# A change to a kernel

A Trainium2 kernel in raw Bass. Each change is traced through the code before it is run; then its result is given, and at the end why.

## The inputs

From the reference program:

~~~python
kernel_name = 'mk_gnn_resnorm_d2_gnn_r32_baa2d3'
~~~

The reference program's inputs, by name, type and shape:

~~~text
x: float32 [3125, 128]
src: int32 [100000]
dst: int32 [100000]
edge_attr_16: float32 [100000, 16]
edge_attr_16_n2: float32 [100000, 16]
L0_gnn_Wq: float32 [128, 64]
L0_gnn_Wang_k: float32 [128, 16]
L0_gnn_Wlin_k: float32 [128, 64]
L0_gnn_W1k: float32 [16, 64]
L0_gnn_b1k: float32 [64]
L0_gnn_W2k: float32 [64, 64]
L0_gnn_Wang_v: float32 [128, 16]
L0_gnn_Wlin_v: float32 [128, 128]
L0_gnn_W1v: float32 [16, 64]
L0_gnn_b1v: float32 [64]
L0_gnn_W2v: float32 [64, 128]
L0_gnn_Wdot: float32 [8, 8]
L0_gnn_Wout: float32 [128, 128]
L1_gnn_W1: float32 [3, 128, 128]
L1_gnn_b1: float32 [3, 128]
L1_gnn_W2: float32 [3, 128, 128]
L1_gnn_b2: float32 [3, 128]
L1_gnn_gamma: float32 [3, 128]
L1_gnn_beta: float32 [3, 128]
~~~

## The kernel

This version passes the check below. Parts that the changes do not touch are left out, as marked.

~~~python
from contextlib import ExitStack
import concourse.bass as bass
from concourse import mybir
F32 = mybir.dt.float32
F16 = mybir.dt.float16
I32 = mybir.dt.int32
BF16 = mybir.dt.bfloat16
ALU = mybir.AluOpType
ACT = mybir.ActivationFunctionType
AX_X = mybir.AxisListType.X
def gnn(nc, x, src, dst, edge_attr, edge_sh, Wq, Wang_k, Wlin_k, W1k, b1k, W2k, Wang_v, Wlin_v, W1v, b1v, W2v,
        Wdot, Wout, L_W1, L_b1, L_W2, L_b2, L_gamma, L_beta, out):
    N, D = x.shape
    E = src.shape[0]
    A = edge_attr.shape[1]
    HID = W1k.shape[1]
    DK = W2k.shape[1]
    HD = Wdot.shape[0]
    H = DK // HD
    L = L_W1.shape[0]
    P = 125
    NB = N // P
    T = E // P
    G = 4
    GE = G * P
    IT = E // (2 * GE)
    CH = 16
    CG = -(-E // (GE * CH))
    CE = CG * GE
    CHH = CH * H
# ... lines 31 to 34 left out
    BUF = 10000
    PIECES = [(0, 4), (4, 7), (7, 10), (10, 13)]
    NC = E // GE
    JA = 2
    GA = JA * P
    NCA = E // GA
    WA = 10
    NWA = -(-N // WA)
    SA = NCA + NWA - 1
    RB = NC + NB - 1
    SB = -(-RB // 16) * 16
    SK = (8, 4)
    QA, QB = SA // SK[0], SB // SK[1]
    PW = NB * WA
    GW = 500 // WA
    NPAIR = SA // 2
# ... lines 51 to 56 stand in the diff
    NV = 8
    BIG = -1.0e30
    V1 = D // H + 1
    W = H * V1
    NG = [(g, min(4, NB - g)) for g in range(0, NB, 4)]
    assert N == NB * P and E == IT * 2 * GE and SA == SK[0] * QA and TWO % 2 == 0 and CHH == 128 and CE == CUT * DE and PIECES[-1][1] == CG and GW * WA == 4 * P
    ctx = ExitStack()
    with ctx:
        def sb(name, shape, dt=F32):
            return ctx.enter_context(nc.sbuf_tensor(name, shape, dt))
        def sem(name):
            return ctx.enter_context(nc.semaphore(name))
# ... lines 69 to 72 left out
        pens = dram("pens", (3, CH * CE + 8), BF16)
        v_table = dram("v_table", (NC, 128, G * W))
        walk_dram = dram("walk_dram", (2, 2, SA), I32)
        DUMMY = 4
        adj = dram("adj", (128, NWA + DUMMY, PW), BF16)
        adj_res = dram("adj_res", (128, NWA + DUMMY, PW), BF16)
# ... lines 79 to 104 left out
        start_row = [sb("startA_row", [1, NCA]), sb("startB_row", [1, NC])]
        step_f, c_f, w_f, wn_f, w_min, c_i, w_i = ([sb(f"{name}{k}", [q, SK[k]], dt) for k, q in enumerate((QA, QB))]
                                                   for name, dt in (("step_f", F32), ("c_f", F32), ("w_f", F32), ("wn_f", F32),
                                                                    ("w_min", F32), ("c_i", I32), ("w_i", I32)))
        walkA = sb("walkA", [1, SA], I32)
        goal = sb("goal", [1, SA], I32)
        walkB = sb("walkB", [1, 2, SB], I32)
        keep = sb("keep", [P, SA])
        loA = sb("loA", [P, SA, JA])
        pairA = sb("pairA", [P, SA, JA])
        dstB = sb("dstB", [P, SB, G])
        flag_f = sb("flag_f", [1, 2])
        flag_i = sb("flag_i", [1, 2], I32)
        flag_col = sb("flag_col", [100, 1])
# ... lines 119 to 125 stand in the diff
        qk = sb("qk", [P, G, DK])
        part_alpha = sb("part_alpha", [P, G * H])
        rad = sb("rad", [P, 2, G, DK + D])
        alpha_mem = sb("alpha_em", [128, CH * CG * G * H])
        alpha_em = alpha_mem[0:P, :]
        W_src, W_rest = (alpha_em[0:A, c:c + 3 * D].rearrange("a (m f) -> a m f", m=3) for c in (5000, 5000 + 3 * D))
        W_parts = alpha_em[0:A, 5000 + 6 * D:5000 + 6 * D + 9 * D // 2].bitcast(BF16).rearrange("a (t m f) -> a t m f", t=3, m=3)
        bufA = sb("bufA", [128, BUF])
# ... lines 134 to 139 left out
        yk, yv, hidT = (bufA[:, k * 2 * GE:(k + 1) * 2 * GE].rearrange("p (q e) -> p q e", q=2) for k in range(3))
        kt = bufA[0:P, 3000:3000 + RING * G * DK].rearrange("p (r j k) -> p r j k", r=RING, j=G)
        v_mem = bufP[:, 2 * 1280:2 * (1280 + 2 * G * W)].bitcast(F32)
        vo_rows = v_mem.rearrange("p (q e) -> p q e", q=2)
        vo = v_mem[0:P, :].rearrange("p (q j f) -> p q j f", q=2, j=G)
        keep_row, junk_row, late_row = (bufP[0:1, 4900 + 2 * SA * n:4900 + 2 * SA * (n + 1)].bitcast(F32) for n in range(3))
        q_now = bufP[:, 9600:9600 + 2 * QP * DK].rearrange("p (k c) -> p k c", k=2)
        al = bufA[:, 0:CE]
        run = bufR[:, 0:CE]
        pen = bufR[:, BUF - CE // 2 - 1:BUF].bitcast(BF16)[:, 0:CE + 1]
        not_first = bufA[:, CE:CE + CE // 2].bitcast(BF16)
        not_last = bufP[:, 0:CE]
        dst_pair = bufR[0:DP, 7850:7850 + DE + 1].bitcast(I32)
        dst_ends = sb("dst_ends", [DP, 2], I32)
        dst_ends_f = sb("dst_ends_f", [DP, 2])
        pen_rows = bufP[0:DP, 0:3 * DE].rearrange("p (w e) -> p w e", w=3)
        tmp = bufA[0:P, 0:NB * D]
        tmp2 = bufA[0:P, 2 * NB * D:3 * NB * D]
# ... lines 158 to 160 left out
        ohl = bufR[0:P, 0:500].bitcast(BF16).rearrange("p (k t j c) -> p k t j c", k=2, t=2, j=JA)
        ohp = bufR[0:P, 500:1500].bitcast(BF16).rearrange("p (k t j c) -> p k t j c", k=2, t=2, j=JA)
        dl = bufR[:, 1500:2000].bitcast(BF16).rearrange("p (k e) -> p k e", k=2)
        ohT = bufR[0:P, 2000:2500].bitcast(BF16).rearrange("p (k e) -> p k e", k=2)
        cnt = bufR[0:P, 2500:3500].rearrange("p (k t c) -> p k t c", k=2, t=2)
        cnt_bf_rows = bufR[:, 3500:4000].bitcast(BF16).rearrange("p (k t c) -> p k t c", k=2, t=2)
        cnt_bf = cnt_bf_rows[0:P]
        cnt_res_rows = bufR[:, 4000:4500].bitcast(BF16).rearrange("p (k t c) -> p k t c", k=2, t=2)
        cnt_res = cnt_res_rows[0:P]
        sT = bufR[0:TERMS * A, 4500:5500].bitcast(BF16).rearrange("p (q w e) -> p q w e", q=2, w=2)
        es_parts = bufP[0:P, 0:4 * G * TERMS * A].rearrange("p (q r t a) -> p q r t a", q=2, r=2 * G, t=TERMS)
        es_rest = bufP[0:P, 4 * G * TERMS * A:4 * G * TERMS * A + 8 * G * A].bitcast(F32).rearrange("p (q r a) -> p q r a", q=2, r=2 * G)
# ... lines 173 to 193 left out
        bank = [ctx.enter_context(nc.psum_tensor(f"bank{i}", [128, 512], F32)) for i in range(8)]
        turned = bank[1][0:TERMS * A, :].bitcast(BF16)[:, 0:2 * G * PW_T].rearrange("p (r e) -> p r e", r=2 * G)
# ... lines 196 to 200 left out
        s_ident0, s_ident, s_iota, s_identb = (sem(n) for n in ("s_ident0", "s_ident", "s_iota", "s_identb"))
        s_zero, s_weights, s_node_weights, s_x_loaded, s_first_dst = (sem(n) for n in ("s_zero", "s_weights", "s_node_weights", "s_x_loaded", "s_first_dst"))
        s_chain, s_pad = sem("s_chain"), sem("s_pad")
        s_start, s_startB, s_steps, s_rows = (sem(n) for n in ("s_start", "s_startB", "s_steps", "s_rows"))
        s_rowsF, s_tabT, s_tab, s_walk_st, s_walk = (sem(n) for n in ("s_rowsF", "s_tabT", "s_tab", "s_walk_st", "s_walk"))
        s_keepr, s_keepT, s_goal = (sem(n) for n in ("s_keepr", "s_keepT", "s_goal"))
# ... lines 207 to 214 stand in the diff
        s_sTc, s_xTc, s_hidc, s_radc = (sem(n) for n in ("s_sTc", "s_xTc", "s_hidc", "s_radc"))
        s_gated, s_values, s_k, s_qk, s_alpha = (sem(n) for n in ("s_gated", "s_values", "s_k", "s_qk", "s_alpha"))
        s_cnt0, s_marked, s_counted, s_taken, s_narrowed, s_dropped = (sem(n) for n in ("s_cnt0", "s_marked", "s_counted", "s_taken", "s_narrowed", "s_dropped"))
        s_adj_st, s_adj_res_st = ([sem(f"{n}{k}") for k in range(2)] for n in ("s_adj_st", "s_adj_res_st"))
        s_afree = sem("s_afree")
        s_dpair0, s_dpair, s_pen_rows, s_pen_st, s_pen, s_not_first, s_not_last = (sem(n) for n in ("s_dpair0", "s_dpair", "s_pen_rows", "s_pen_st", "s_pen", "s_not_first", "s_not_last"))
        s_relaid, s_alT, s_alc, s_ala = (sem(n) for n in ("s_relaid", "s_alT", "s_alc", "s_ala"))
        s_endsd, s_endT, s_carT, s_rowE = (sem(n) for n in ("s_endsd", "s_endT", "s_carT", "s_rowE"))
        s_sub, s_exp, s_eT, s_eTc, s_eTa = (sem(n) for n in ("s_sub", "s_exp", "s_eT", "s_eTc", "s_eTa"))
        s_values_ld = [sem(f"s_values_ld{u}") for u in range(NV)]
        s_onehot, s_weighted, s_product, s_summed = (sem(n) for n in ("s_onehot", "s_weighted", "s_product", "s_summed"))
        s_divided, s_nfT, s_nfc, s_ready = (sem(n) for n in ("s_divided", "s_nfT", "s_nfc", "s_ready"))
        s_adj_ld = [sem(f"s_adj_ld{k}") for k in range(2)]
        s_main, s_adj_res_ld, s_aggregated, s_h = (sem(n) for n in ("s_main", "s_adj_res_ld", "s_aggregated", "s_h"))
        s_high, s_rest, s_mid, s_parts = (sem(n) for n in ("s_high", "s_rest", "s_mid", "s_parts"))
        s_mlp1, s_mlp1c, s_mlp2, s_mlp2c = (sem(n) for n in ("s_mlp1", "s_mlp1c", "s_mlp2", "s_mlp2c"))
        s_stats, s_var, s_root, s_normed, s_backT, s_back = (sem(n) for n in ("s_stats", "s_var", "s_root", "s_normed", "s_backT", "s_back"))
        s_out = sem("s_out")
        def done(g):
            return g + 3
# ... lines 235 to 242 left out
        def one_pair(i, q):
            return [(2 * i + q + TWO, q, i + TWO // 2)]
# ... lines 245 to 256 left out
        def _(sp):
# ... lines 258 to 268 left out
            with nc.allow_non_contiguous_dma(reason="one value for each part of a row"):
# ... lines 270 to 272 left out
                for u in range(CUT):
                    sp.dma_start(dst_ends[u:DP - CUT:CUT, :], whole_rows[:, 0:CE:CE - 1]).then_inc(s_dpair, 16)
                sp.dma_start(dst_ends[DP - CUT:DP, 0:1], dst[E // CE * CE:E // CE * CE + 1].partition_broadcast(CUT)).then_inc(s_dpair, 16)
            loads = [(Wq_sb[:, :], Wq), (Wlk[:, :], Wlin_k), (Wlv[:, :], Wlin_v),
                     (W_src[:, 0, 0:HID], W1k), (W_src[:, 0, HID:], W1v), (W2c[0:HID, 0:DK], W2k), (W2c[HID:, DK:], W2v),
                     (b1c[0:HID, :], b1k.rearrange("(a b) -> a b", b=1)),
                     (b1c[HID:, :], b1v.rearrange("(a b) -> a b", b=1)),
                     (Wang_sb[:, 0, :], Wang_k), (Wang_sb[:, 1, :], Wang_v)]
# ... lines 281 to 286 stand in the diff
                    for w, tab in enumerate((c_i[k], w_i[k])):
                        sp.dma_start(walk_dram[k, w, 0:SK[k] * q].rearrange("(k q) -> q k", k=SK[k]), tab[:, :]).then_inc(s_walk_st, 16)
                sp.wait_ge(s_walk_st, 64)
                sp.dma_start(walkA[:, :], walk_dram[0, 1:2, :]).then_inc(s_walk, 16)
                sp.dma_start(walkB[:, 0, :], walk_dram[1, 0:1, 0:SB]).then_inc(s_walk, 16)
                sp.dma_start(walkB[:, 1, :], walk_dram[1, 1:2, 0:SB]).then_inc(s_walk, 16)
# ... lines 293 to 298 left out
            for t in range(TERMS):
                sp.dma_start(W_st[t * A:(t + 1) * A, :, :], W_parts[:, W_PART[t], :, :]).then_inc(s_wst, 16)
            sp.wait_ge(s_pen_rows, 1)
            with nc.allow_non_contiguous_dma(reason="a single value behind the rows"):
                sp.dma_start(pens[:, 0:DP * DE].rearrange("w (p e) -> p w e", e=DE), pen_rows).then_inc(s_pen_st, 16)
                sp.dma_start(pens[0:1, DP * DE:DP * DE + 1], pen_rows[DP - 1:DP, 1, 0:1]).then_inc(s_pen_st, 16)
            sp.wait_ge(s_qnc, len(range(0, NB, 8)) + 1)
# ... lines 306 to 321 stand in the diff
                b = sp.value_load(walkB[0:1, 1, bass.ds(s, 1)], min_val=0, max_val=NB - 1)
                sp.dma_start(q_now[:, k, :], q_table[bass.ds(b, 1)][0]).then_inc(s_q_now[k], 16)
            over_sp = {}
            def put(n, k, t):
                w = sp.value_load(goal[0:1, bass.ds(n, 1)], min_val=0, max_val=NWA + DUMMY - 1)
                sp.dma_start(adj[:, bass.ds(w, 1), :].rearrange("p o c -> p (o c)"), cnt_bf_rows[:, k, t, :]).then_inc(s_adj_st[k], 16)
            def put_rest(n, k, t):
                w = sp.value_load(goal[0:1, bass.ds(n, 1)], min_val=0, max_val=NWA + DUMMY - 1)
                sp.dma_start(adj_res[:, bass.ds(w, 1), :].rearrange("p o c -> p (o c)"), cnt_res_rows[:, k, t, :]).then_inc(s_adj_res_st[k], 16)
            def puts(m, k):
                sp.wait_ge(s_narrowed, m + 3)
                sp.sem_inc(s_pad, 1)
                for t in range(2):
                    put(2 * m + t, k, t)
                with sp.If(over_sp["reg"]):
                    sp.wait_ge(s_dropped, m + 1)
                    sp.sem_inc(s_pad, 1)
                    for t in range(2):
# ... lines 340 to 357 stand in the diff
            for q in range(2):
                load_dl(0, q)
            sp.wait_ge(s_qst, 16)
            sp.wait_ge(s_pen_st, 32)
            def load_row(tile, w, r, n, landed):
                sp.dma_start(tile[r * H:(r + 1) * H, 0:n], pens[w, r * CE:r * CE + n].partition_broadcast(H)).then_inc(landed, 16)
            for r in range(CH):
                load_row(pen, 0, r, CE + 1, s_pen)
            sp.wait_ge(s_goal, 1)
            load_q(0, 0)
            sp.wait_ge(s_flag, 1)
            over_sp["reg"] = sp.value_load(flag_i[0:1, 0:1], min_val=0, max_val=1)
            sp.wait_ge(s_cnt0, 1)
# ... lines 371 to 398 stand in the diff
                for q in range(2):
                    slot(i, q, two_pairs(2 * i + q - 1))
            slot(TWO // 2, 0, two_pairs(TWO - 1))
            slot(TWO // 2, 1, one_pair(TWO // 2, 0))
            with sp.Fori(TWO // 2 + 1, IT - 2) as i:
                slot(i, 0, one_pair(i - 1, 1))
                slot(i, 1, one_pair(i, 0))
# ... lines 406 to 413 stand in the diff
            with sp.If(over_sp["reg"]):
                for k in range(2):
# ... lines 416 to 432 stand in the diff
                for u in range(0, NV, 2):
                    c = sp.value_load(walkB[0:1, 0, bass.ds(NV * i + u, 1)], min_val=0, max_val=NC - 1)
                    sp.wait_ge(s_weighted, NV * i + u + 1)
                    sp.sem_inc(s_pad, 1)
                    sp.dma_start(v_ring[:, u, :], v_table[bass.ds(c, 1)][0]).then_inc(s_values_ld[u], 16)
            def residue(n):
                w0, nw = NA[n % NGRP]
                with sp.If(over):
                    sp.wait_ge(s_main, n + 1)
                    sp.dma_start(adj_sb[n % 2][:, 0:nw, :], adj_res[:, w0:w0 + nw, :]).then_inc(s_adj_res_ld, 16)
                sp.sem_inc(s_pad, 1)
            for n, (l, d) in enumerate(LG):
# ... lines 445 to 447 left out
                elif n == 0:
                    sp.wait_ge(s_summed, SB + 4)
                else:
                    sp.wait_ge(s_ready, 1)
                sp.dma_start(adj_sb[n % 2][:, 0:nw, :], adj[:, w0:w0 + nw, :]).then_inc(s_adj_ld[n % 2], 16)
# ... lines 453 to 460 left out
        def _(pool):
# ... lines 462 to 494 left out
            with pool.Fori(0, SB // NV) as i:
                for u in range(NV):
# ... lines 497 to 500 left out
                    pool.tensor_tensor(gs[:, u % 4, :, :].rearrange("p j (h v) -> p j h v", h=H),
                                       v_ring[0:P, u, :].rearrange("p (j h v) -> p j h v", j=G, h=H),
                                       e.unsqueeze(3).to_broadcast([P, G, H, V1]), ALU.mult).then_inc(s_weighted, 1)
        @block.scalar
        def _(act):
            for s in (s_sTc, s_xTc, s_hidc, s_radc):
                act.sem_inc(s, 2)
            act.wait_ge(s_wangT, 1)
            act.copy(W_src[:, 1:3, :], bank[7][0:A, 0:2 * D].rearrange("p (w f) -> p w f", w=2)).then_inc(s_wang, 1)
            for k, (g, m) in enumerate(NG):
                act.wait_ge(s_xnT, k + 1)
                act.copy(fT[:, g * P:(g + m) * P], bank[k % 2][:, 0:m * P]).then_inc(s_xn, 1)
            for k, (g, m) in enumerate(NG):
# ... lines 514 to 522 stand in the diff
                act.wait_ge(s_turned, done(g))
                act.wait_ge(s_gated, two_ago(g))
                act.copy(xT[:, q, :], bank[0][:, 0:GE]).then_inc(s_xTc, 1)
                act.wait_ge(s_hidden, two_ago(g))
                act.copy(sT[:, q, :, :].rearrange("p w (j e) -> p (w j) e", j=G), turned[:, :, 0:P]).then_inc(s_sTc, 1)
            def part1(i, q, g):
# ... lines 529 to 535 stand in the diff
                         es_rest[:, q, :, :].unsqueeze(2).to_broadcast([P, 2 * G, 2, A])).then_inc(s_part2, 1)
            def relu(g, q):
                act.wait_ge(s_hidden, done(g))
                act.wait_ge(s_edges, two_ago(g))
                act.activation(hidT[:, q, :], bank[1][:, 0:GE], ACT.Relu, bias=b1c[:, 0:1]).then_inc(s_hidc, 1)
            def rads(g, q):
                act.wait_ge(s_edges, done(g))
                act.wait_ge(s_values, two_ago(g))
                for b in range(2):
                    r = act.copy(rad[:, q, 2 * b:2 * b + 2, :], pair_bank(b)[:, :, 0:DK + D])
# ... lines 546 to 551 stand in the diff
                act.copy(cnt_bf[:, k, :, :], cnt[:, k, :, :]).then_inc(s_narrowed, 1)
            def slot(i, q, pairs):
                g = 2 * i + q
# ... lines 555 to 559 left out
                for m, k, seen in pairs:
                    narrow(m, k, seen)
                if within(g + 3):
                    part2(1 - q, g + 3)
# ... lines 564 to 575 stand in the diff
            part2(0, 2)
            slot(0, 0, [])
            slot(0, 1, two_pairs(0))
            with act.Fori(1, TWO // 2) as i:
# ... lines 580 to 582 left out
            slot(TWO // 2, 1, one_pair(TWO // 2, 0))
            with act.Fori(TWO // 2 + 1, IT - 2) as i:
                slot(i, 0, one_pair(i - 1, 1))
                slot(i, 1, one_pair(i, 0))
            for i in (IT - 2, IT - 1):
                slot(i, 0, one_pair(i - 1, 1))
# ... lines 589 to 594 stand in the diff
                         bank[1][:, 0:GE].rearrange("c (j p) -> c j p", j=G)).then_inc(s_ala, 1)
            def weights(a, b):
                for k in range(a, b):
                    if k % 2 == 1:
                        act.wait_ge(s_eT, k + 1)
                        act.copy(by_row(alpha_em)[:, k], bank[5][0:P, :].rearrange("p (j r h) -> p j r h", j=G, r=CH)).then_inc(s_eTa, 1)
# ... lines 601 to 606 left out
            with act.Fori(0, SB // NV) as i:
                for u in range(1, NV, 2):
                    c = act.value_load(walkB[0:1, 0, bass.ds(NV * i + u, 1)], min_val=0, max_val=NC - 1)
                    act.wait_ge(s_weighted, NV * i + u + 1)
                    act.sem_inc(s_pad, 1)
                    act.dma_start(v_ring[:, u, :], v_table[bass.ds(c, 1)][0]).then_inc(s_values_ld[u], 16)
# ... lines 613 to 647 left out
        def _(pe):
# ... lines 649 to 660 left out
            for w in range(2):
                mm = pe.transpose(bank[7][0:A, w * D:(w + 1) * D], Wang_sb[:, w, :], ident[:, :])
            mm.then_inc(s_wangT, 1)
            pe.wait_ge(s_x_loaded, 16)
            for k, (g, m) in enumerate(NG):
                if k >= 2:
                    pe.wait_ge(s_xn, k - 1)
                for b in range(m):
                    mm = pe.transpose(bank[k % 2][:, b * P:(b + 1) * P], x_nm[:, g + b, :], ident[0:P, 0:P])
# ... lines 670 to 677 left out
            for k, g in enumerate(range(0, NB, 8)):
                if k >= 1:
                    pe.wait_ge(s_qnc, k)
                for b in range(g, min(g + 8, NB)):
                    mm = pe.matmul(bank[4][0:P, (b - g) * DK:(b - g + 1) * DK], lhsT=h1T[0:DK, b * P:(b + 1) * P],
# ... lines 683 to 687 left out
            for tab, q, js in ((dlA, QA, JA), (srcR, QA, JA), (dstRB, QB, G)):
                pe.wait_ge(s_rowsF, 1 if q == QA else 2)
                for k in range(SK[q == QB]):
                    if n >= 2:
                        pe.wait_ge(s_tab, n - 1)
                    for j in range(js):
                        edges_j = slice(j * P, (j + 1) * P) if js == JA else slice(j, GE, G)
                        mm = pe.transpose(bank[6 + n % 2][0:P, j * q:(j + 1) * q], tab[:, k, edges_j], ident[0:q, 0:q])
                    mm.then_inc(s_tabT, 1)
# ... lines 697 to 699 left out
            for h in range(2):
                mm = pe.matmul(bank[6 + h][0:P, 0:SA // 2], lhsT=ones[:, 0:P], rhs=keep_row[:, h * (SA // 2):(h + 1) * (SA // 2)], start=True, stop=True)
            mm.then_inc(s_keepT, 1)
            pe.wait_ge(s_goal, 1)
            def turn(i, q, g, first=False):
                pe.wait_ge(s_x_rows[q], 16 * G * i + 16 * G)
                pe.wait_ge(s_part3, g + 1)
                pe.wait_ge(s_xTc, one_ago(g))
                if not first:
                    pe.wait_ge(s_qk, g - 2)
# ... lines 710 to 716 stand in the diff
                mm.then_inc(s_turned, 1)
            def features(q, g):
                pe.wait_ge(s_sTc, done(g))
# ... lines 720 to 722 left out
                pe.wait_ge(s_hidc, one_ago(g))
                pe.matmul(bank[1][:, 0:GE], lhsT=W_st[:, 0, :], rhs=sT[:, q, 0, :], start=True, stop=True).then_inc(s_hidden, 1)
            def edges(q, g):
                pe.wait_ge(s_gated, done(g))
                pe.wait_ge(s_hidc, done(g))
                pe.wait_ge(s_values, one_ago(g))
                pe.wait_ge(s_radc, one_ago(g))
                for j in range(G):
# ... lines 731 to 733 left out
                    mm = pe.matmul(bank[6][0:P, j * D:(j + 1) * D], lhsT=yv[:, q, e], rhs=Wlv[:, :], start=True, stop=True)
                mm.then_inc(s_edges, 1)
            def count(m, k):
                pe.wait_ge(s_marked, m + 1)
                pe.wait_ge(s_taken, m + 2)
                for t in range(2):
                    for j in range(JA):
# ... lines 741 to 752 stand in the diff
                g = 2 * i + q
# ... lines 754 to 770 stand in the diff
            for q in range(2):
                slot(0, q, two_pairs(q))
            with pe.Fori(1, TWO // 2) as i:
                for q in range(2):
                    slot(i, q, two_pairs(2 * i + q))
            with pe.Fori(TWO // 2, IT - 2) as i:
                for q in range(2):
                    slot(i, q, one_pair(i, q))
# ... lines 779 to 788 stand in the diff
                    pe.wait_ge(s_ala if k % 2 else s_alc, k // 2)
                for j in range(G):
                    mm = pe.transpose(bank[k % 2][:, j * P:(j + 1) * P], relaid[:, k, j].rearrange("p r h -> p (r h)"), ident[0:P, 0:P])
                mm.then_inc(s_alT, 1)
            pe.wait_ge(s_endsd, 1)
            for w in range(4):
                mm = pe.transpose(bank[2][0:1, w * CHH:(w + 1) * CHH], ends[:, w:w + 1], ident[:, :])
            mm.then_inc(s_endT, 1)
            pe.wait_ge(s_rowE, 1)
            for w in range(2):
                mm = pe.matmul(bank[3][:, w:w + 1], lhsT=row_c[:, w, :], rhs=ones[:, 0:1], start=True, stop=True)
            mm.then_inc(s_carT, 1)
            for n, (a, b) in enumerate(PIECES):
                pe.wait_ge(s_exp, n + 1)
                for k in range(a, b):
                    if k >= 2:
                        pe.wait_ge(s_eTa if k % 2 else s_eTc, k // 2)
                    for j in range(G):
                        mm = pe.transpose(bank[4 + k % 2][0:P, j * CHH:(j + 1) * CHH], al[:, k * GE + j:(k + 1) * GE:G], ident[:, :])
                    mm.then_inc(s_eT, 1)
            with pe.Fori(0, SB // 4) as i:
                for u in range(4):
# ... lines 811 to 814 left out
                    for j in range(G):
                        mm = pe.matmul(bank[u][0:P, 0:W], lhsT=oh[:, u, j, :], rhs=gs[:, u, j, :], start=(j == 0), stop=(j == G - 1))
                    mm.then_inc(s_product, 1)
            pe.wait_ge(s_divided, 1)
            for k, (g, m) in enumerate(NG):
                if k >= 2:
                    pe.wait_ge(s_nfc, k - 1)
                for b in range(m):
                    mm = pe.transpose(bank[k % 2][:, b * P:(b + 1) * P], tmp[:, (g + b) * D:(g + b + 1) * D], ident[0:P, 0:P])
# ... lines 824 to 826 left out
            for k, (g, m) in enumerate(NG):
                if k >= 2:
                    pe.wait_ge(s_normed, k - 1)
                for b in range(m):
                    mm = pe.matmul(bank[2 + k % 2][0:P, b * D:(b + 1) * D], lhsT=fT[:, (g + b) * P:(g + b + 1) * P], rhs=Wout_sb[:, :],
# ... lines 832 to 834 left out
            for k, (g, m) in enumerate(NG):
                if k >= 2:
                    pe.wait_ge(s_nfc, NGRP + k - 1)
                for b in range(m):
                    mm = pe.transpose(bank[k % 2][:, b * P:(b + 1) * P], x_nm[:, g + b, :], ident[0:P, 0:P])
# ... lines 840 to 842 left out
            over = pe.value_load(flag_i[0:1, 0:1], min_val=0, max_val=1)
            def products(n, first):
# ... lines 845 to 847 left out
                for b in range(NB):
                    for w in range(3):
                        mm = pe.matmul(o, lhsT=parts[:, b, w, :], rhs=cols[:, b], start=first and b == 0 and w == 0,
# ... lines 851 to 868 left out
            for l in range(L):
# ... lines 870 to 887 left out
                for k, (g, m) in enumerate(NG):
# ... lines 889 to 893 left out
                    for b in range(m):
                        mm = pe.transpose(bank[6 + k % 2][0:P, b * D:(b + 1) * D], fT[:, (g + b) * P:(g + b + 1) * P], ident[:, :])
                    mm.then_inc(s_backT, 1)
        @block.vector
        def _(dve):
# ... lines 899 to 1013 left out
            dve.sem_inc(s_goal, 1)
            def gated(q, g):
                dve.wait_ge(s_xTc, done(g))
                dve.wait_ge(s_hidden, done(g))
                dve.wait_ge(s_edges, two_ago(g))
                dve.tensor_tensor(yk[:, q, :], xT[:, q, :], bank[2][:, 0:GE], ALU.mult)
                dve.tensor_tensor(yv[:, q, :], xT[:, q, :], bank[3][:, 0:GE], ALU.mult).then_inc(s_gated, 1)
            def finish(i, q, g):
                dve.wait_ge(s_radc, done(g))
                for b in range(2):
                    home = kt[:, bass.ds(g % RING, 1), 2 * b:2 * b + 2, :].rearrange("p o j k -> p (o j) k")
                    dve.tensor_tensor(home, rad[:, q, 2 * b:2 * b + 2, 0:DK], pair_bank(b)[:, :, DK + D:], ALU.mult).then_inc(s_k, 1)
                if not (isinstance(i, int) and i == 0):
                    dve.wait_ge(s_values_st[q], 16 * i)
                dve.tensor_tensor(vo[:, q, :, :].rearrange("p j (h v) -> p j h v", h=H)[:, :, :, 0:D // H],
                                  rad[:, q, :, DK:].rearrange("p j (h v) -> p j h v", h=H),
                                  bank[6][0:P, :].rearrange("p (j h v) -> p j h v", j=G, h=H), ALU.mult).then_inc(s_values, 1)
            def one_hot(i, q, s):
# ... lines 1032 to 1043 stand in the diff
                if not isinstance(s, int) or s >= 1:
                    dve.wait_ge(s_alpha, s)
                o = alpha_em[:, bass.ds(c * (G * H), G * H)]
                dve.tensor_tensor(o, o, part_alpha[:, :], ALU.add).then_inc(s_alpha, 1)
# ... lines 1048 to 1054 left out
            def take(m, k):
                dve.wait_ge(s_counted, m + 3)
                dve.wait_ge(s_narrowed, m + 1)
                dve.wait_ge(s_taken, m + 2)
                dve.scalar_tensor_tensor(out=cnt[:, k, 0, :], in0=cnt[:, 1 - k, 1, :], scalar=keep[:, bass.ds(2 * m, 1)],
                                         in1=bank[4][0:P, 0:PW], op0=ALU.mult, op1=ALU.add).then_inc(s_half, 1)
                dve.wait_ge(s_half, m + 1)
                dve.scalar_tensor_tensor(out=cnt[:, k, 1, :], in0=cnt[:, k, 0, :], scalar=keep[:, bass.ds(2 * m + 1, 1)],
                                         in1=bank[4][0:P, PW:2 * PW], op0=ALU.mult, op1=ALU.add).then_inc(s_taken, 1)
            def drop(pairs):
                with dve.If(over):
                    for m, k, seen in pairs:
                        dve.wait_ge(s_narrowed, m + 3)
                        dve.wait_ge(s_taken, m + 3)
                        dve.wait_ge(s_adj_res_st[k], 32 * seen + 16)
                        dve.tensor_tensor(cnt_res[:, k, :, :], cnt[:, k, :, :], cnt_bf[:, k, :, :], ALU.subtract).then_inc(s_dropped, 1)
                        dve.wait_ge(s_dropped, m + 1)
                        dve.sem_inc(s_pad, 1)
                dve.sem_inc(s_pad, 1)
            over = dve.value_load(flag_i[0:1, 0:1], min_val=0, max_val=1)
# ... lines 1075 to 1080 left out
            dve.memset(cnt, 0.0)
            dve.memset(cnt_bf_rows, 0.0)
            link(dve.memset(cnt_res_rows, 0.0))
# ... lines 1084 to 1090 stand in the diff
                dve.tensor_tensor(es_parts[:, q, :, 5, :], es_rest[:, q, :, :], es_parts[:, q, :, 3, :],
                                   ALU.subtract).then_inc(s_part3, 1)
            def slot(i, q, pairs, before):
# ... lines 1094 to 1097 left out
                    rest1(1 - q, g + 3)
                for m, k, seen in pairs:
                    mark(m, k)
# ... lines 1101 to 1113 stand in the diff
            gated(0, 0)
            rest1(0, 2)
            part3(0, 2)
            slot(0, 0, two_pairs(0), [])
            slot(0, 1, two_pairs(1), two_pairs(0))
            with dve.Fori(1, TWO // 2) as i:
                for q in range(2):
                    slot(i, q, two_pairs(2 * i + q), two_pairs(2 * i + q - 1))
            slot(TWO // 2, 0, one_pair(TWO // 2, 0), two_pairs(TWO - 1))
            slot(TWO // 2, 1, one_pair(TWO // 2, 1), one_pair(TWO // 2, 0))
            with dve.Fori(TWO // 2 + 1, IT - 2) as i:
                slot(i, 0, one_pair(i, 0), one_pair(i - 1, 1))
                slot(i, 1, one_pair(i, 1), one_pair(i, 0))
            for i in (IT - 2, IT - 1):
# ... lines 1128 to 1137 stand in the diff
                dve.wait_ge(s_values_st[q], 16 * IT)
            dve.wait_ge(s_counted, NPAIR + 2)
            for a, b in PIECES:
                dve.tensor_copy(relaid[:, a:b].rearrange("p k j r h -> p (k j) r h"),
                                alpha_em.rearrange("p (r t h) -> p t r h", r=CH, h=H)[:, a * G:b * G]).then_inc(s_relaid, 1)
# ... lines 1143 to 1147 left out
            dve.wait_ge(s_pen, 16 * CH)
# ... lines 1149 to 1155 left out
            dve.wait_ge(s_not_last, 16 * CH)
# ... lines 1157 to 1319 left out
~~~

## The check

Each version is built for the chip and then run in the instruction-level simulator with its race detector on. The run must end, and the outputs must be finite and agree with the reference within bounds. A version can fail by a data race, a semaphore race, a deadlock, NaN or inf, wrong values, a read of memory that it has not written, or a refusal by the build. The simulator fills memory that was never written with NaN and refuses most reads of bytes that still belong to an earlier tile. The race detector takes semaphore waits and drains, with what follows from them, as order. Queue order serves between TensorE's matmuls and transposes, except in the row-tile case below; on another engine it does not order a compute instruction's write after an earlier compute instruction's read, whatever the distance. It also counts as data races, when nothing orders them, two engines on one PSUM bank and 32-partition quadrant, reads included; two matmuls from different row tiles of one tiling mode into one bank and quadrant; and two Pool instructions in which different Q7 cores both read or both write the same 16 partitions, the cores being counted from each operand's start partition. A wait on an engine's compute instruction covers its earlier compute instructions. Most reads of SBUF or PSUM bytes last written under another tensor's name are refused, padding included.

## Change 1, to the kernel above

~~~diff
--- before.py
+++ after.py
@@ -51,6 +51,7 @@
     TWO = NPAIR - NC
     RING = 27
     QP = 3
+    IDX = [(2, 50), (50, 100), (100, 150), (150, NC)]
     TERMS = 6
     W_PART = (0, 1, 2, 0, 1, 0)
     PW_T = P + 1
@@ -119,7 +120,7 @@
         x_nm = sb("x_nm", [P, NB, D])
         idx_src = sb("idx_src", [P, NC * G], I32)
         idx_slot = sb("idx_slot", [P, 2, G], I32)
-        es = sb("es", [P, 2, G, 2, A])
+        es = sb("es", [P, 2, 2, G, A])
         xg = sb("xg", [P, 2 * G, D])
         iota_col_i = sb("iota_col_i", [128, 1], I32)
         iota_col = sb("iota_col", [128, 1])
@@ -207,8 +208,8 @@
         s_deg0, s_degrees, s_degT, s_flagT, s_flag = (sem(n) for n in ("s_deg0", "s_degrees", "s_degT", "s_flagT", "s_flag"))
         s_wangT, s_wang, s_wparts, s_wst = (sem(n) for n in ("s_wangT", "s_wang", "s_wparts", "s_wst"))
         s_xnT, s_xn, s_qT, s_qTc, s_qn, s_qnc, s_qst = (sem(n) for n in ("s_xnT", "s_xn", "s_qT", "s_qTc", "s_qn", "s_qnc", "s_qst"))
-        s_idx, s_attributes, s_x_rows, s_values_st, s_dl, s_q_now = ([sem(f"{n}{q}") for q in range(2)] for n in ("s_idx", "s_attributes", "s_x_rows", "s_values_st", "s_dl", "s_q_now"))
-        s_idx_x = sem("s_idx_x")
+        s_attributes, s_x_rows, s_values_st, s_dl, s_q_now = ([sem(f"{n}{q}") for q in range(2)] for n in ("s_attributes", "s_x_rows", "s_values_st", "s_dl", "s_q_now"))
+        s_idx_x, s_idx0, s_idx = sem("s_idx_x"), sem("s_idx0"), sem("s_idx")
         s_dl_rows, s_dl_st, s_ohT, s_q_edges, s_reduced, s_half = (sem(n) for n in ("s_dl_rows", "s_dl_st", "s_ohT", "s_q_edges", "s_reduced", "s_half"))
         s_part1, s_rest1, s_part2, s_part3 = (sem(n) for n in ("s_part1", "s_rest1", "s_part2", "s_part3"))
         s_turned, s_hidden, s_edges = (sem(n) for n in ("s_turned", "s_hidden", "s_edges"))
@@ -281,6 +282,11 @@
             loads += [(Wdot_bd[h * HD:(h + 1) * HD, h * HD:(h + 1) * HD], Wdot) for h in range(H)]
             for a, b in loads:
                 sp.dma_start(a, b).then_inc(s_weights, 16)
+            src_v = src.rearrange("(g p j) -> p g j", p=P, j=G)
+            rows_of = idx_src.rearrange("p (g j) -> p g j", j=G)
+            sp.dma_start(rows_of[:, 0:2, :], src_v[:, 0:2, :]).then_inc(s_idx0, 16)
+            for a, b in IDX:
+                sp.dma_start(rows_of[:, a:b, :], src_v[:, a:b, :]).then_inc(s_idx, 16)
             sp.wait_ge(s_steps, 1)
             with nc.allow_non_contiguous_dma(reason="two numbers for each step"):
                 for k, q in enumerate((QA, QB)):
@@ -306,16 +312,12 @@
             sp.dma_start(q_table.rearrange("b p c -> p b c"), q_rows).then_inc(s_qst, 16)
             sp.wait_ge(s_dl_rows, 1)
             sp.dma_start(local_dst.rearrange("(k q) (j p) -> q k j p", k=SK[1], j=G), dl_rows).then_inc(s_dl_st, 16)
-            src_v = src.rearrange("(i q p j) -> i q p j", p=P, q=2, j=G)
             dl_v = local_dst.rearrange("(i q) e -> i q e", q=2)
             ea_v = edge_attr.rearrange("(i q p j) a -> i q p j a", p=P, q=2, j=G)
             sh_v = edge_sh.rearrange("(i q p j) a -> i q p j a", p=P, q=2, j=G)
             v_v = v_table.rearrange("(i q) p f -> i q p f", q=2)
             def one(view, i):
                 return view[bass.ds(i, 1)] if not isinstance(i, int) else view[i:i + 1]
-            def load_idx(i, q):
-                at = bass.ds((2 * i + q) * G, G)
-                sp.dma_start(idx_src[:, at], one(src_v, i)[0, q]).then_inc(s_idx[q], 16)
             def load_dl(i, q):
                 sp.dma_start(dl[:, q, :], one(dl_v, i)[0, q].partition_broadcast(128)).then_inc(s_dl[q], 16)
             def load_q(s, k):
@@ -340,18 +342,15 @@
                         put_rest(2 * m + t, k, t)
                 sp.sem_inc(s_pad, 1)
             def load_es(i, q):
-                sp.dma_start(es[:, q, :, 0, :], one(ea_v, i)[0, q]).then_inc(s_attributes[q], 16)
-                sp.dma_start(es[:, q, :, 1, :], one(sh_v, i)[0, q]).then_inc(s_attributes[q], 16)
+                sp.dma_start(es[:, q, 0, :, :], one(ea_v, i)[0, q]).then_inc(s_attributes[q], 16)
+                sp.dma_start(es[:, q, 1, :, :], one(sh_v, i)[0, q]).then_inc(s_attributes[q], 16)
             def store(i, q):
                 sp.wait_ge(s_values, done(2 * i + q))
                 sp.sem_inc(s_pad, 1)
                 sp.dma_start(one(v_v, i)[0, q], vo_rows[:, q, :]).then_inc(s_values_st[q], 16)
             for q in range(2):
-                load_idx(0, q)
                 load_es(0, q)
             for q in range(2):
-                sp.wait_ge(s_idx[q], 16)
-                load_idx(1, q)
                 sp.wait_ge(s_rest1, q + 1)
                 load_es(1, q)
             sp.wait_ge(s_dl_st, 16)
@@ -371,28 +370,31 @@
             for k in range(2):
                 sp.dma_start(adj[:, NWA + 2 + k, :], cnt_bf_rows[:, k, 0, :]).then_inc(s_adj_st[k], 16)
                 sp.dma_start(adj_res[:, NWA + 2 + k, :], cnt_res_rows[:, k, 0, :]).then_inc(s_adj_res_st[k], 16)
+            for r in range(CH):
+                load_row(not_first, 1, r, CE, s_not_first)
             def next_loads(i, q, g):
                 if within(g + 4):
-                    sp.wait_ge(s_idx[q], 16 * i + 32)
-                    sp.sem_inc(s_pad, 1)
-                    load_idx(i + 2, q)
                     sp.wait_ge(s_rest1, g + 3)
                     sp.sem_inc(s_pad, 1)
                     load_es(i + 2, q)
-            def next_step(i, q, s):
+            def next_block(q, s):
                 sp.wait_ge(s_q_edges, one_ago(s))
                 sp.sem_inc(s_pad, 1)
                 load_q(s + 1, 1 - q)
+            def next_row(i, q, s):
                 sp.wait_ge(s_ohT, done(s))
                 sp.sem_inc(s_pad, 1)
                 load_dl(i + 1, q)
             def slot(i, q, pairs):
                 g = 2 * i + q
+                next_block(q, g)
+                if not (isinstance(g, int) and g == 0):
+                    store(i - 1 + q, 1 - q)
                 next_loads(i, q, g)
                 for m, k, seen in pairs:
-                    puts(m, k)
-                next_step(i, q, g)
-                store(i, q)
+                    if k == 0:
+                        puts(m, k)
+                next_row(i, q, g)
             slot(0, 0, [])
             slot(0, 1, two_pairs(0))
             with sp.Fori(1, TWO // 2) as i:
@@ -406,8 +408,7 @@
             for i in (IT - 2, IT - 1):
                 slot(i, 0, one_pair(i - 1, 1))
                 slot(i, 1, one_pair(i, 0))
-            for m, k, seen in one_pair(IT - 1, 1):
-                puts(m, k)
+            store(IT - 1, 1)
             for k in range(2):
                 sp.wait_ge(s_adj_st[k], 16 * NPAIR + 16)
                 sp.wait_ge(s_adj_res_st[k], 16)
@@ -416,17 +417,17 @@
                     sp.wait_ge(s_adj_res_st[k], 16 * NPAIR + 16)
                 sp.sem_inc(s_pad, 1)
             sp.sem_inc(s_afree, 1)
+            for q in range(2):
+                sp.wait_ge(s_values_st[q], 16 * IT)
+            sp.wait_ge(s_turned, done(NC - 1))
+            for r in range(CH):
+                load_row(not_last, 2, r, CE, s_not_last)
             with sp.Fori(IT, SB // 2 - 1) as i:
                 for q in range(2):
-                    next_step(i, q, 2 * i + q)
+                    next_block(q, 2 * i + q)
+                    next_row(i, q, 2 * i + q)
             sp.wait_ge(s_q_edges, one_ago(SB - 2))
             load_q(SB - 1, 1)
-            sp.wait_ge(s_alpha, SB)
-            for q in range(2):
-                sp.wait_ge(s_values_st[q], 16 * IT)
-            for tile, w, landed in ((not_last, 2, s_not_last), (not_first, 1, s_not_first)):
-                for r in range(CH):
-                    load_row(tile, w, r, CE, landed)
             over = over_sp["reg"]
             sp.wait_ge(s_sub, len(PIECES))
             with sp.Fori(0, SB // NV) as i:
@@ -514,9 +515,9 @@
                 act.wait_ge(s_qT, k + 1)
                 act.copy(h1T[0:DK, g * P:(g + m) * P], bank[2 + k % 2][0:DK, 0:m * P]).then_inc(s_qTc, 1)
             def index_x(i, q, g):
-                act.wait_ge(s_idx[q], 16 * i + 16)
                 act.wait_ge(s_turned, two_ago(g))
                 act.copy(idx_slot[:, q, :], idx_src[:, bass.ds(g * G, G)]).then_inc(s_idx_x, 1)
+            act.wait_ge(s_idx0, 16)
             index_x(0, 0, 0)
             index_x(0, 1, 1)
             def copies(g, q):
@@ -529,7 +530,7 @@
                 act.wait_ge(s_attributes[q], 32 * i + 32)
                 act.wait_ge(s_turned, two_ago(g))
                 act.copy(es_parts[:, q, :, 0:3, :],
-                         es[:, q, :, :, :].rearrange("p j w a -> p (j w) a").unsqueeze(2).to_broadcast([P, 2 * G, 3, A])).then_inc(s_part1, 1)
+                         es[:, q, :, :, :].rearrange("p w j a -> p (w j) a").unsqueeze(2).to_broadcast([P, 2 * G, 3, A])).then_inc(s_part1, 1)
             def part2(q, g):
                 act.wait_ge(s_rest1, g + 1)
                 act.copy(es_parts[:, q, :, 3:5, :],
@@ -546,6 +547,25 @@
                 r.then_inc(s_radc, 1)
             act.wait_ge(s_goal, 1)
             act.sem_inc(s_narrowed, 2)
+            act.wait_ge(s_flag, 1)
+            over = act.value_load(flag_i[0:1, 0:1], min_val=0, max_val=1)
+            def put(n, k, t):
+                w = act.value_load(goal[0:1, bass.ds(n, 1)], min_val=0, max_val=NWA + DUMMY - 1)
+                act.dma_start(adj[:, bass.ds(w, 1), :].rearrange("p o c -> p (o c)"), cnt_bf_rows[:, k, t, :]).then_inc(s_adj_st[k], 16)
+            def put_rest(n, k, t):
+                w = act.value_load(goal[0:1, bass.ds(n, 1)], min_val=0, max_val=NWA + DUMMY - 1)
+                act.dma_start(adj_res[:, bass.ds(w, 1), :].rearrange("p o c -> p (o c)"), cnt_res_rows[:, k, t, :]).then_inc(s_adj_res_st[k], 16)
+            def puts(m, k):
+                act.wait_ge(s_narrowed, m + 3)
+                act.sem_inc(s_pad, 1)
+                for t in range(2):
+                    put(2 * m + t, k, t)
+                with act.If(over):
+                    act.wait_ge(s_dropped, m + 1)
+                    act.sem_inc(s_pad, 1)
+                    for t in range(2):
+                        put_rest(2 * m + t, k, t)
+                act.sem_inc(s_pad, 1)
             def narrow(m, k, seen):
                 act.wait_ge(s_taken, m + 3)
                 act.wait_ge(s_adj_st[k], 32 * seen + 16)
@@ -564,12 +584,16 @@
                 rads(g, q)
                 if within(g + 2):
                     copies(g + 2, q)
+                for m, k, seen in pairs:
+                    if k == 1:
+                        puts(m, k)
             act.wait_ge(s_pen_st, 32)
             for q in range(2):
                 part1(0, q, q)
                 part2(q, q)
             copies(0, 0)
             relu(0, 0)
+            act.wait_ge(s_idx, 16 * len(IDX))
             index_x(1, 0, 2)
             part1(1, 0, 2)
             copies(1, 1)
@@ -589,6 +613,7 @@
                 slot(i, 1, one_pair(i, 0))
             for m, k, seen in one_pair(IT - 1, 1):
                 narrow(m, k, seen)
+                puts(m, k)
             for k in range(1, CG, 2):
                 act.wait_ge(s_alT, k + 1)
                 act.copy(al[:, k * GE:(k + 1) * GE].rearrange("c (p j) -> c j p", j=G),
@@ -710,7 +735,7 @@
                 pe.wait_ge(s_hidc, one_ago(g))
                 for w in range(2):
                     for j in range(G):
-                        pe.transpose(turned[:, w * G + j, 0:P], es_parts[:, q, 2 * j + w, :, :].rearrange("p t a -> p (t a)"),
+                        pe.transpose(turned[:, w * G + j, 0:P], es_parts[:, q, w * G + j, :, :].rearrange("p t a -> p (t a)"),
                                      ident_bf[0:P, 0:P])
                 for j in range(G):
                     mm = pe.transpose(bank[0][:, j * P:(j + 1) * P], xg[:, q * G + j, :], ident[0:P, 0:P])
@@ -741,12 +766,12 @@
                         mm = pe.matmul(bank[4][0:P, t * PW:(t + 1) * PW], lhsT=ohl[:, k, t, j, :], rhs=ohp[:, k, t, j, :],
                                        start=(j == 0), stop=(j == JA - 1))
                 mm.then_inc(s_counted, 1)
-            def q_edges(i, k, s):
+            def q_edges(i, k, s, o=bank[0]):
                 pe.wait_ge(s_ohT, done(s))
                 pe.wait_ge(s_q_now[k], 16 * i + 16)
                 for j in range(G):
                     for t in range(QP):
-                        mm = pe.matmul(bank[0][0:P, j * DK:(j + 1) * DK], lhsT=ohT[:, k, j * P:(j + 1) * P],
+                        mm = pe.matmul(o[0:P, j * DK:(j + 1) * DK], lhsT=ohT[:, k, j * P:(j + 1) * P],
                                        rhs=q_now[0:P, k, t * DK:(t + 1) * DK], start=(t == 0), stop=(t == QP - 1))
                 mm.then_inc(s_q_edges, 1)
             def slot(i, q, pairs):
@@ -754,17 +779,17 @@
                 if within(g + 1):
                     features(1 - q, g + 1)
                 edges(q, g)
+                m, k, seen = pairs[0]
+                count(m, k)
                 if within(g + 2):
                     turn(i + 1, q, g + 2, isinstance(g, int) and g == 0)
-                m, k, seen = pairs[0]
-                count(m, k)
+                for m, k, seen in pairs[1:]:
+                    count(m, k)
                 if within(g + 2):
                     pe.wait_ge(s_xTc, done(g + 2))
                 else:
                     pe.wait_ge(s_qk, g)
                 q_edges(i, q, g)
-                for m, k, seen in pairs[1:]:
-                    count(m, k)
             turn(0, 0, 0, True)
             features(0, 0)
             turn(0, 1, 1, True)
@@ -779,10 +804,11 @@
             for i in (IT - 2, IT - 1):
                 for q in range(2):
                     slot(i, q, one_pair(i, q))
+            pe.wait_ge(s_hidc, done(NC - 1))
             with pe.Fori(IT, SB // 2) as i:
                 for q in range(2):
-                    pe.wait_ge(s_qk, 2 * i + q)
-                    q_edges(i, q, 2 * i + q)
+                    pe.wait_ge(s_qk, 2 * i + q - 1)
+                    q_edges(i, q, 2 * i + q, bank[1 - q])
             for k in range(CG):
                 pe.wait_ge(s_relaid, 1 + sum(k >= b for a, b in PIECES))
                 if k >= 2:
@@ -1032,12 +1058,12 @@
                 dve.wait_ge(s_dl[q], 16 * i + 16)
                 dve.wait_ge(s_q_edges, two_ago(s))
                 dve.tensor_scalar(ohT[:, q, :], dl[0:P, q, :], iota_col[0:P, :], None, ALU.is_equal).then_inc(s_ohT, 1)
-            def alpha(s, keys_made=None):
+            def alpha(s, keys_made=None, of=bank[0]):
                 c = dve.value_load(walkB[0:1, 0, bass.ds(s, 1)], min_val=0, max_val=NC - 1)
                 dve.wait_ge(s_q_edges, done(s))
                 dve.wait_ge(s_k, keys_made or 2 * s + 2)
                 dve.tensor_tensor(qk[:, :, :], kt[:, bass.ds(c % RING, 1), :, :].rearrange("p o j k -> p (o j) k"),
-                                  bank[0][0:P, 0:G * DK].rearrange("p (j k) -> p j k", j=G), ALU.mult).then_inc(s_qk, 1)
+                                  of[0:P, 0:G * DK].rearrange("p (j k) -> p j k", j=G), ALU.mult).then_inc(s_qk, 1)
                 dve.wait_ge(s_qk, s + 1)
                 dve.reduce_sum(part_alpha[:, :], qk[:, :, :].rearrange("p j (h k) -> p (j h) k", h=H), axis=AX_X).then_inc(s_reduced, 1)
                 dve.wait_ge(s_reduced, s + 1)
@@ -1084,7 +1110,7 @@
             dve.sem_inc(s_cnt0, 1)
             def rest1(q, g):
                 dve.wait_ge(s_part1, g + 1)
-                dve.tensor_tensor(es_rest[:, q, :, :], es[:, q, :, :, :].rearrange("p j w a -> p (j w) a"),
+                dve.tensor_tensor(es_rest[:, q, :, :], es[:, q, :, :, :].rearrange("p w j a -> p (w j) a"),
                                    es_parts[:, q, :, 0, :], ALU.subtract).then_inc(s_rest1, 1)
             def part3(q, g):
                 dve.wait_ge(s_part2, g + 1)
@@ -1101,13 +1127,13 @@
                 if within(g + 3):
                     part3(1 - q, g + 3)
                 one_hot(i, q, g)
-                finish(i, q, g)
                 if before:
                     drop(before)
                 take(*pairs[0][0:2])
-                alpha(g)
+                finish(i, q, g)
                 for m, k, seen in pairs[1:]:
                     take(m, k)
+                alpha(g)
             for q in range(2):
                 rest1(q, q)
                 part3(q, q)
@@ -1128,10 +1154,14 @@
                 slot(i, 0, one_pair(i, 0), one_pair(i - 1, 1))
                 slot(i, 1, one_pair(i, 1), one_pair(i, 0))
             drop(one_pair(IT - 1, 1))
-            with dve.Fori(IT, SB // 2) as i:
+            one_hot(IT, 0, NC)
+            with dve.Fori(IT, SB // 2 - 1) as i:
                 for q in range(2):
-                    one_hot(i, q, 2 * i + q)
-                    alpha(2 * i + q, 2 * NC)
+                    one_hot(i + q, 1 - q, 2 * i + q + 1)
+                    alpha(2 * i + q, 2 * NC, bank[1 - q])
+            one_hot(SB // 2 - 1, 1, SB - 1)
+            for q in range(2):
+                alpha(SB - 2 + q, 2 * NC, bank[1 - q])
             dve.wait_ge(s_alpha, SB)
             dve.wait_ge(s_afree, 1)
             for q in range(2):
~~~

### Trace

1. The hunks, in order.
- `IDX` splits `idx_src` into four column ranges after the first two chunks.
- `es` becomes [P, 2, 2, G, A].
- `s_idx` becomes one semaphore, and `s_idx0` is new.
- SP loads all indices early, and `load_idx` goes.
- `load_es` writes the new layout.
- `not_first` is loaded before the main loop. `next_step` splits into `next_block` and `next_row`. `store` runs one chunk late. SP keeps only the `k == 0` puts.
- `not_last` is loaded after the last turn, and the `s_alpha` wait goes.
- ACT waits on the new index semaphores, reads `es` w-major and issues the `k == 1` puts.
- PE transposes `w * G + j`, moves `count`, and alternates bank[0]/bank[1] in the tail.
- DVE moves `finish` and `alpha`, and runs `one_hot` one step ahead in the tail.

2. Sizes. G=4, P=125, GE=500, CG=13, CE=6500. `cnt` has 1000 words over 2·2·PW, so PW=250 and NB=25. D=128. H=8 from CHH=128. CG allows NC from 193 to 208; the walk below takes NC=200, IT=100, which fits `IDX`. Then SA=400+313-1=712, NPAIR=356, TWO=156, SB=224.

3. Are indices ready? `rows_of[:, 0:2, :]` is 8 columns under `s_idx0`, and ACT waits for 16 before `index_x(0,0,0)` and `index_x(0,1,1)`. The four others give 64, and `act.wait_ge(s_idx, 16 * len(IDX))` stands before chunk 2. Only full counts are used, so no partial DMA completion passes a wait. Ranges 2..50..100..150..NC leave no gap.

4. `es` layout. The DMA puts attributes at w=0 and harmonics at w=1. ACT and DVE both flatten `(w j)`, and PE reads `w * G + j` into `turned[:, w * G + j]`. Row r has the same meaning in all three. `load_es(i+2,q)` still waits `s_rest1 >= g+3`, and `rest1` itself waits on `s_part1`, so both readers of chunk g+2 are finished.

5. SP order. At g=0: `next_block` loads q for step 1, no store, `load_es` for chunk 4, then dl for chunk 2 after `s_ohT`. At g=1: q_edges(0) is awaited, then `store(0, 0)`. At g=2: `store(0, 1)`. The last is `store(IT - 1, 1)`, so each chunk is stored once. DVE reuses `vo` at g only after `16 * i`, which asks for the store of g-2, issued in SP slot g-1. That slot needs only q_edges(g-2) and values(g-2) ahead of it. No cycle.

6. Split puts. Does one semaphore now receive two unordered streams? SP increments `s_adj_st[0]` and ACT `s_adj_st[1]`; the initial SP increment on each is awaited by `narrow` through `32 * seen + 16` before the first put of that k. In the one-pair phase m=2i+q+156 has parity q=k. Each k receives 178 pairs times 32 plus 16, which equals 16·356+16, the final wait. ACT's DMA follows `act.wait_ge(s_narrowed, m + 3)`, so its copy has completed. The dummy-row choice inside `goal` is left out.

7. Can ACT's puts deadlock through `s_dropped`? ACT reaches them after narrow, rads(g) and copies(g+2). DVE reaches `drop(before)` after `one_hot`, before `finish(g)`, and needs only the narrowing already done and older DMA completions. PE's edges(g) does not wait for this drop. SP's k=0 put needs the same drop. Both finish.

8. Count and take. PE runs edges(g), count(first), turn(g+2), count(second), q_edges. DVE takes the first pair, runs finish, takes the second, then alpha. Count of the second waits `s_taken >= m+2`, supplied by the first take. turn(g+2) needs `s_qk >= g`, given by alpha(g-1), so bank[0] is free. q_edges waits for `s_xTc` done(g+2), supplied by ACT after rads(g). Bank[4] is handed over through `s_counted` and `s_taken`.

9. Tail. PE step 200 writes bank[1]; `pe.wait_ge(s_hidc, done(NC - 1))` covers the last relu of bank[1], while alpha(199) still reads bank[0]. Step 201 writes bank[0] after `s_qk >= 200`, which covers step 199. DVE alpha(200) reads bank[1] and alpha(201) bank[0], matching. One_hot(s+1) waits for q_edges(s-1), which read the same half of ohT. DVE's loop ends at i=110: one_hot(222), alpha(221). Then one_hot(223), alpha(222) in bank[1], alpha(223) in bank[0]. SP's loop ends by loading dl 223 and q 222, and `load_q(SB - 1, 1)` supplies the last. Counts agree.

10. `not_last` is bufP columns 0..6500 while alphas still run. Aliases: `es_parts` and `es_rest`, closed by `s_turned` done(NC-1), since each turn follows part3; `vo`, columns 2560..4736, closed by both `s_values_st` waits at 16·IT; pen_rows, closed by `s_pen_st`; `keep_row` and `junk_row`, closed by `s_goal`. `q_now` begins at 9600, outside. Some other bufP views are left out.

11. `not_first` is bufA columns 6500..9750 on all partitions, now written before the main loop. The three pairs yk, yv, hidT end at 3000. `kt` covers 3000 to 3000+27·4·DK, written by every `finish`. Does it reach 6500? With DK=32 it ends at 6456, 44 words short. With DK=64 it ends at 9912, and finish(14), at 6584, would write into these columns. The printed lines do not fix DK as far as they are traced here. The groups of eight blocks in bank[4] bound it at 64 without requiring it. The source rows are ready by `sp.wait_ge(s_pen_st, 32)`. DVE's later use waits for its full count in lines partly left out.

12. New operands: ACT's DMAs are DRAM writes from SBUF without cast, legal on that queue as the Trainium skill's DMA page states for HWDGE. The `idx_src` load keeps its last dimension contiguous. SBUF growth is nil, as `es` keeps its size.

13. Weighing. Every handover with printed lines closes. The riskiest new access is the early `not_first` write beside `kt`. It is closed by `3000:3000 + RING * G * DK` if DK is 32, and the keys overwrite the mask if DK is 64. No fault is established by the lines as traced, so the forecast leans narrowly to a pass.

Verdict before the run: it passes the check (chance of passing: 59 in 100).

### Result

The version produced NaN or inf.

~~~text
NonfiniteError: bufA has 485 nan elements, 0.189453125%
~~~

## Trying a fix

Step 11 found this overlap as its DK=64 branch. The message's 485 nan elements are 0.189453125% of 256000, likely 128 rows of 2000 BF16 values, near what arbitrary low halves of F32 keys give. Loading `not_first` after `s_alpha` reaches `SB` supplies the missing order.

~~~diff
--- before.py
+++ after.py
@@ -371,6 +371,4 @@
                 sp.dma_start(adj[:, NWA + 2 + k, :], cnt_bf_rows[:, k, 0, :]).then_inc(s_adj_st[k], 16)
                 sp.dma_start(adj_res[:, NWA + 2 + k, :], cnt_res_rows[:, k, 0, :]).then_inc(s_adj_res_st[k], 16)
-            for r in range(CH):
-                load_row(not_first, 1, r, CE, s_not_first)
             def next_loads(i, q, g):
                 if within(g + 4):
@@ -429,4 +427,7 @@
             sp.wait_ge(s_q_edges, one_ago(SB - 2))
             load_q(SB - 1, 1)
+            sp.wait_ge(s_alpha, SB)
+            for r in range(CH):
+                load_row(not_first, 1, r, CE, s_not_first)
             over = over_sp["reg"]
             sp.wait_ge(s_sub, len(PIECES))
~~~

The last `alpha` follows every write and read of `kt`, so `not_first` can no longer be overwritten by keys. Sixteen loads still bring `s_not_first` to its old total, and the wait for `SB` stands at its earlier place, after the last `load_q`, so no cycle arises. `not_last` stays early; a left-out view of `bufP` or a race hidden by the NaN remains the main risk, smaller than the gain. Chance of passing: 80 in 100.

The patched version passed the check.

The pass bears out the overlap of `not_first` with `kt`; it does not show which instruction reported the NaN, and the patched version was not run on a chip. The patch cures the fault. It gives up the early `not_first` load and its overlap with the chunk loop, while `not_last` stays early. Waiting for `s_qk` at `SB` would also follow the last read of `kt`; no run tested that.

## Why change 1 failed

The rule, from the code: the mask may be loaded only after the last use of the `kt` slots that share its memory, because both are views of `bufA`. Before the change, `sp.wait_ge(s_alpha, SB)` held the load until the last `alpha` had read its keys. A chip would be harmed too, since ordinary stores of keys replace the mask (not run).

The trace in hindsight. Step 11 found the right overlap but dropped it: "The printed lines do not fix DK". Step 13 then passed the version on that. The printed lines do state DK: `DK = W2k.shape[1]`, and `L0_gnn_W2k` is [64, 64], so DK is 64. `range(0, NB, 8)` with `(b - g) * DK` fills a 512-word bank exactly. `RING = 27` is the largest ring that fits `BUF = 10000` behind 3000 at 256 words a slot; with DK = 32 there would be room for 54. Step 1 noted that "the `s_alpha` wait goes", but no step listed what it protected, the last read of `kt`.

The message reports only the NaN, not a data race.

To carry over. When a load is moved ahead of a removed wait, list every view that aliases its destination and follow each one's writes up to the load's reader. If a dimension is not printed, weigh buffer, ring and bank sizes before treating the harmless value as equally likely.
